# Zeroing of the Moe spill rows moved into stage 1, the Pool rstd slot shifted, and the TensorE chunk loop unrolled

A Trainium2 kernel in raw Bass, reviewed for correctness before it was run.

## The reference

~~~python
import numpy as np
import jax
import jax.numpy as jnp
def _softmax(x, axis=-1):
    return jax.nn.softmax(x, axis=axis)
def _gelu(x):
    return jax.nn.gelu(x, approximate=True)
def _silu(x):
    return jax.nn.silu(x)
def _sigmoid(x):
    return jax.nn.sigmoid(x)
def _layernorm(x, axis=-1, eps=1e-05):
    m = jnp.mean(x, axis=axis, keepdims=True)
    v = jnp.var(x, axis=axis, keepdims=True)
    return (x - m) / jnp.sqrt(v + eps)
def _scatter_add(tgt, idx, src, axis=0):
    return tgt.at[idx].add(src)
def _segment_sum(src, seg, n):
    return jax.ops.segment_sum(src, seg, n)
kernel_name = 'mk_prb_d1_jaxref_r4_4b6281'
def setup_inputs(seed: int=0):
    np.random.seed(seed)
    _w = jnp.asarray
    def _L0_attn_setup():
        import jax, jax.numpy as jnp
        import numpy as np
        D_MODEL, D_STATE, D_CONV, EXPAND = (512, 16, 4, 2)
        D_INNER = EXPAND * D_MODEL
        DT_RANK = -(-D_MODEL // 16)
        B_SZ, L = (2, 256)
        def _mamba_forward(hidden_states, in_proj_w, conv_w, conv_b, x_proj_w, dt_proj_w, dt_proj_b, A, D, out_proj_w):
            proj = jnp.einsum('bld,ed->ble', hidden_states, in_proj_w)
            x, gate = jnp.split(proj, 2, axis=-1)
            xc = x.transpose(0, 2, 1)
            xc = jax.lax.conv_general_dilated(xc, conv_w[:, None, :], window_strides=(1,), padding=[(D_CONV - 1, 0)], feature_group_count=D_INNER, dimension_numbers=('NCH', 'OIH', 'NCH'))
            xc = jax.nn.silu(xc + conv_b[None, :, None])
            xt = xc.transpose(0, 2, 1)
            ssm = jnp.einsum('bld,ed->ble', xt, x_proj_w)
            ts, Bm, Cm = jnp.split(ssm, [DT_RANK, DT_RANK + D_STATE], axis=-1)
            dt = jnp.einsum('blr,dr->bld', ts, dt_proj_w)
            dt = jax.nn.softplus(dt + dt_proj_b)
            def step(state, inp):
                dt_t, x_t, B_t, C_t = inp
                dA = jnp.exp(dt_t[..., None] * A)
                dBx = dt_t[..., None] * B_t[:, None, :] * x_t[..., None]
                state = state * dA + dBx
                y = jnp.einsum('bds,bs->bd', state, C_t)
                return (state, y)
            xs = (dt.transpose(1, 0, 2), xt.transpose(1, 0, 2), Bm.transpose(1, 0, 2), Cm.transpose(1, 0, 2))
            state0 = jnp.zeros((hidden_states.shape[0], D_INNER, D_STATE), jnp.float32)
            _, ys = jax.lax.scan(step, state0, xs)
            y = ys.transpose(1, 0, 2) + xt * D
            y = y * jax.nn.silu(gate)
            return jnp.einsum('bld,ed->ble', y, out_proj_w)
        key = jax.random.key(seed)
        ks = jax.random.split(key, 10)
        s = 0.02
        return {'hidden_states': jax.random.normal(ks[0], (B_SZ, L, D_MODEL), jnp.float32), 'in_proj_w': jax.random.normal(ks[1], (2 * D_INNER, D_MODEL), jnp.float32) * s, 'conv_w': jax.random.normal(ks[2], (D_INNER, D_CONV), jnp.float32) * 0.1, 'conv_b': jax.random.normal(ks[3], (D_INNER,), jnp.float32) * 0.1, 'x_proj_w': jax.random.normal(ks[4], (DT_RANK + 2 * D_STATE, D_INNER), jnp.float32) * s, 'dt_proj_w': jax.random.normal(ks[5], (D_INNER, DT_RANK), jnp.float32) * s, 'dt_proj_b': jax.random.normal(ks[6], (D_INNER,), jnp.float32) * 0.1 - 4.0, 'A': -jax.random.uniform(ks[7], (D_INNER, D_STATE), jnp.float32, 1.0, 16.0), 'D': jnp.ones((D_INNER,), jnp.float32), 'out_proj_w': jax.random.normal(ks[8], (D_MODEL, D_INNER), jnp.float32) * s}
    _L0_attn_in = _L0_attn_setup()
    def _L0_ffn_setup():
        import jax, jax.numpy as jnp
        import numpy as np
        E, K, H, I = (64, 6, 512, 352)
        NS = 2
        IS = NS * I
        CAP = 64
        T_TOKENS = (1, 256)
        SCALE = 0.02
        def _moe_infer(x, gate_w, w_gate, w_up, w_down):
            T = x.shape[0]
            TK = T * K
            logits = x @ gate_w.T
            scores = jax.nn.softmax(logits, axis=-1)
            topk_w, topk_i = jax.lax.top_k(scores, K)
            flat_i = topk_i.reshape(-1)
            flat_w = topk_w.reshape(-1)
            token_ids = jnp.arange(TK, dtype=jnp.int32) // K
            order = jnp.argsort(flat_i)
            sorted_e = flat_i[order]
            counts = jnp.bincount(flat_i, length=E)
            starts = jnp.concatenate([jnp.zeros((1,), counts.dtype), jnp.cumsum(counts)[:-1]])
            pos_sorted = jnp.arange(TK) - starts[sorted_e]
            pos = jnp.zeros((TK,), jnp.int32).at[order].set(pos_sorted.astype(jnp.int32))
            valid = pos < CAP
            slot = jnp.where(valid, pos, CAP)
            buf = jnp.zeros((E, CAP + 1, H), x.dtype).at[flat_i, slot].set(x[token_ids])
            g = jnp.einsum('ech,ehi->eci', buf, w_gate)
            u = jnp.einsum('ech,ehi->eci', buf, w_up)
            y = jnp.einsum('eci,eih->ech', jax.nn.silu(g) * u, w_down)
            out_slots = y[flat_i, slot] * (flat_w * valid)[:, None]
            return out_slots.reshape(T, K, H).sum(axis=1)
        key = jax.random.key(seed)
        ks = jax.random.split(key, 8)
        f32 = jnp.float32
        return {'hidden_states': jax.random.normal(ks[0], (*T_TOKENS, H), f32), 'gate_w': jax.random.normal(ks[1], (E, H), f32) * SCALE, 'w_gate': jax.random.normal(ks[2], (E, H, I), f32) * SCALE, 'w_up': jax.random.normal(ks[3], (E, H, I), f32) * SCALE, 'w_down': jax.random.normal(ks[4], (E, I, H), f32) * SCALE, 'sw_gate': jax.random.normal(ks[5], (H, IS), f32) * SCALE, 'sw_up': jax.random.normal(ks[6], (H, IS), f32) * SCALE, 'sw_down': jax.random.normal(ks[7], (IS, H), f32) * SCALE}
    _L0_ffn_in = _L0_ffn_setup()
    _d = {'L0_attn_hidden_states': _L0_attn_in['hidden_states'], 'L0_attn_in_proj_w': _L0_attn_in['in_proj_w'], 'L0_attn_conv_w': _L0_attn_in['conv_w'], 'L0_attn_conv_b': _L0_attn_in['conv_b'], 'L0_attn_x_proj_w': _L0_attn_in['x_proj_w'], 'L0_attn_dt_proj_w': _L0_attn_in['dt_proj_w'], 'L0_attn_dt_proj_b': _L0_attn_in['dt_proj_b'], 'L0_attn_A': _L0_attn_in['A'], 'L0_attn_D': _L0_attn_in['D'], 'L0_attn_out_proj_w': _L0_attn_in['out_proj_w'], 'L0_ffn_gate_w': _L0_ffn_in['gate_w'], 'L0_ffn_w_gate': _L0_ffn_in['w_gate'], 'L0_ffn_w_up': _L0_ffn_in['w_up'], 'L0_ffn_w_down': _L0_ffn_in['w_down'], 'L0_ffn_sw_gate': _L0_ffn_in['sw_gate'], 'L0_ffn_sw_up': _L0_ffn_in['sw_up'], 'L0_ffn_sw_down': _L0_ffn_in['sw_down']}
    _x0 = _d['L0_attn_hidden_states']
    _d['L0_attn_hidden_states'] = jax.random.normal(jax.random.fold_in(jax.random.key(seed), 1), (1, 2048, 512), dtype=_x0.dtype)
    del _x0
    return _d
def reference(L0_attn_hidden_states, L0_attn_in_proj_w, L0_attn_conv_w, L0_attn_conv_b, L0_attn_x_proj_w, L0_attn_dt_proj_w, L0_attn_dt_proj_b, L0_attn_A, L0_attn_D, L0_attn_out_proj_w, L0_ffn_gate_w, L0_ffn_w_gate, L0_ffn_w_up, L0_ffn_w_down, L0_ffn_sw_gate, L0_ffn_sw_up, L0_ffn_sw_down):
    def _L0_attn_ref(hidden_states, in_proj_w, conv_w, conv_b, x_proj_w, dt_proj_w, dt_proj_b, A, D, out_proj_w):
        import jax, jax.numpy as jnp
        import numpy as np
        D_MODEL, D_STATE, D_CONV, EXPAND = (512, 16, 4, 2)
        D_INNER = EXPAND * D_MODEL
        DT_RANK = -(-D_MODEL // 16)
        B_SZ, L = (2, 256)
        def _mamba_forward(hidden_states, in_proj_w, conv_w, conv_b, x_proj_w, dt_proj_w, dt_proj_b, A, D, out_proj_w):
            proj = jnp.einsum('bld,ed->ble', hidden_states, in_proj_w)
            x, gate = jnp.split(proj, 2, axis=-1)
            xc = x.transpose(0, 2, 1)
            xc = jax.lax.conv_general_dilated(xc, conv_w[:, None, :], window_strides=(1,), padding=[(D_CONV - 1, 0)], feature_group_count=D_INNER, dimension_numbers=('NCH', 'OIH', 'NCH'))
            xc = jax.nn.silu(xc + conv_b[None, :, None])
            xt = xc.transpose(0, 2, 1)
            ssm = jnp.einsum('bld,ed->ble', xt, x_proj_w)
            ts, Bm, Cm = jnp.split(ssm, [DT_RANK, DT_RANK + D_STATE], axis=-1)
            dt = jnp.einsum('blr,dr->bld', ts, dt_proj_w)
            dt = jax.nn.softplus(dt + dt_proj_b)
            def step(state, inp):
                dt_t, x_t, B_t, C_t = inp
                dA = jnp.exp(dt_t[..., None] * A)
                dBx = dt_t[..., None] * B_t[:, None, :] * x_t[..., None]
                state = state * dA + dBx
                y = jnp.einsum('bds,bs->bd', state, C_t)
                return (state, y)
            xs = (dt.transpose(1, 0, 2), xt.transpose(1, 0, 2), Bm.transpose(1, 0, 2), Cm.transpose(1, 0, 2))
            state0 = jnp.zeros((hidden_states.shape[0], D_INNER, D_STATE), jnp.float32)
            _, ys = jax.lax.scan(step, state0, xs)
            y = ys.transpose(1, 0, 2) + xt * D
            y = y * jax.nn.silu(gate)
            return jnp.einsum('bld,ed->ble', y, out_proj_w)
        return _mamba_forward(hidden_states, in_proj_w, conv_w, conv_b, x_proj_w, dt_proj_w, dt_proj_b, A, D, out_proj_w)
    def _L0_ffn_ref(hidden_states, gate_w, w_gate, w_up, w_down, sw_gate, sw_up, sw_down):
        import jax, jax.numpy as jnp
        import numpy as np
        E, K, H, I = (64, 6, 512, 352)
        NS = 2
        IS = NS * I
        CAP = 64
        T_TOKENS = (1, 256)
        SCALE = 0.02
        def _moe_infer(x, gate_w, w_gate, w_up, w_down):
            T = x.shape[0]
            TK = T * K
            logits = x @ gate_w.T
            scores = jax.nn.softmax(logits, axis=-1)
            topk_w, topk_i = jax.lax.top_k(scores, K)
            flat_i = topk_i.reshape(-1)
            flat_w = topk_w.reshape(-1)
            token_ids = jnp.arange(TK, dtype=jnp.int32) // K
            order = jnp.argsort(flat_i)
            sorted_e = flat_i[order]
            counts = jnp.bincount(flat_i, length=E)
            starts = jnp.concatenate([jnp.zeros((1,), counts.dtype), jnp.cumsum(counts)[:-1]])
            pos_sorted = jnp.arange(TK) - starts[sorted_e]
            pos = jnp.zeros((TK,), jnp.int32).at[order].set(pos_sorted.astype(jnp.int32))
            valid = pos < CAP
            slot = jnp.where(valid, pos, CAP)
            buf = jnp.zeros((E, CAP + 1, H), x.dtype).at[flat_i, slot].set(x[token_ids])
            g = jnp.einsum('ech,ehi->eci', buf, w_gate)
            u = jnp.einsum('ech,ehi->eci', buf, w_up)
            y = jnp.einsum('eci,eih->ech', jax.nn.silu(g) * u, w_down)
            out_slots = y[flat_i, slot] * (flat_w * valid)[:, None]
            return out_slots.reshape(T, K, H).sum(axis=1)
        orig_shape = hidden_states.shape
        x = hidden_states.reshape(-1, orig_shape[-1])
        y = _moe_infer(x, gate_w, w_gate, w_up, w_down).reshape(orig_shape)
        shared = jax.nn.silu(hidden_states @ sw_gate) * (hidden_states @ sw_up) @ sw_down
        return y + shared
    x = L0_attn_hidden_states
    xn = _layernorm(x, axis=-1)
    x = x + _L0_attn_ref(xn, L0_attn_in_proj_w, L0_attn_conv_w, L0_attn_conv_b, L0_attn_x_proj_w, L0_attn_dt_proj_w, L0_attn_dt_proj_b, L0_attn_A, L0_attn_D, L0_attn_out_proj_w) + _L0_ffn_ref(xn, L0_ffn_gate_w, L0_ffn_w_gate, L0_ffn_w_up, L0_ffn_w_down, L0_ffn_sw_gate, L0_ffn_sw_up, L0_ffn_sw_down)
    return x
_drawn_inputs = setup_inputs
def setup_inputs(seed=0):
    import zlib
    import numpy as np
    out = dict(_drawn_inputs(seed))
    spreads = {'L0_attn_D': (1.0, 0.2)}
    factors = {}
    for name, (base, spread) in spreads.items():
        noise = np.random.default_rng([zlib.crc32(name.encode()), seed]).standard_normal(out[name].shape)
        drawn = base * np.exp(spread * noise) if base else spread * noise
        out[name] = jnp.asarray(drawn.astype(out[name].dtype))
    for name, factor in factors.items():
        out[name] = (out[name] * factor).astype(out[name].dtype)
    return out
~~~

## The kernel before

This version passed the check below.

Parts that the change does not touch are left out, as marked.

~~~python
from contextlib import ExitStack
import concourse.bass as bass
from concourse import mybir
F32 = mybir.dt.float32
I32 = mybir.dt.int32
U32 = mybir.dt.uint32
F32R = mybir.dt.float32r
ALU = mybir.AluOpType
ACT = mybir.ActivationFunctionType
AX = mybir.AxisListType.X
P = 128
T, H = 2048, 512
KH = H // P
CH = 512
NCH = T // CH
TJ = CH // P
DI, NS, RANK, TAPS = 1024, 16, 32, 4
ND = DI // P
STEPS = NCH * ND
E, TOPK, CAP, I = 64, 6, 64, 352
NP = E // 2
ISH = 704
NI = (ISH + P - 1) // P
ITAIL = ISH - (NI - 1) * P
IK = [(0, 128), (128, 128), (256, 96)]
XS = H + E
ROWS = T + CAP
GS = 2
NG = NS // GS
EPS = 1e-5
HD = P // 2
NB = 4
DB = P // NB
NM = NS // NB
JD = 4
BTC = JD * NS
GATHER_AT, SCATTER_AT = 0, 4
DT_AT, GATE_AT, HH_AT = 1, 3, 5
WEIGHT_AT, SOFTPLUS_AT, SILU_AT, DT_COPY_AT, DIAG_AT = 2, 3, 4, 5, 6
X_LO_AT, X_HI_AT = 4, 5
NBUF = 4
assert NP == STEPS
def stage1(nc, io, keep):
    with ExitStack() as ctx:
        def sb(name, shape, dt=F32):
            return ctx.enter_context(nc.sbuf_tensor(name, shape, dt))
        def ps(name, shape):
            return ctx.enter_context(nc.psum_tensor(name, shape, F32))
        def sem(name):
            return ctx.enter_context(nc.semaphore(name))
# ... lines 51 to 76 left out
        with ExitStack() as own:
            eioi = own.enter_context(nc.sbuf_tensor("expert_iota_i", [P, TJ, E], I32))
# ... lines 79 to 84 left out
        eq = tile_in.wu[:, :, :, :].rearrange("p a k i -> p (a k i)")[:, 0:TOPK * TJ * E].rearrange("p (k n) -> p k n", k=TOPK)
        wu_flat = tile_in.wu[:, :, :, :].rearrange("p a k i -> p (a k i)")
        zl0, r0 = (wu_flat[:, TOPK * TJ * E + n * CH:TOPK * TJ * E + (n + 1) * CH] for n in range(2))
        val = sb("rank_if_chosen", [P, TJ, E])
        V = sb("rank_candidates", [E, CAP + CH])
        lst = sb("slot_rank", [E, CAP])
        lt1 = sb("slot_tmp1", [E, CAP])
        lt2 = sb("slot_tmp2", [E, CAP])
        lidx = sb("slot_token", [E, CAP])
        lid2 = sb("slot_token_pairs", [NP, 2 * CAP])
        lid2s = sb("slot_token_sums", [NP, 2 * CAP])
        xr = sb("conv_in", [P, ND, CH + TAPS - 1])
        xt = sb("conv_out", [P, ND, CH])
# ... lines 98 to 109 left out
        s_var, s_rstd, s_xn = sem("var_ready"), sem("rstd_ready"), sem("xn_ready")
        s_xT, s_xnT = sem("xT_in_psum"), sem("xnT_ready")
        s_lps, s_lT, s_lg = sem("logitsT_in_psum"), sem("logitsT_ready"), sem("logits_in_psum")
        s_sh, s_ex, s_sc = sem("shift_ready"), sem("exp_ready"), sem("scores_ready")
        s_val, s_vps, s_V, s_list = sem("rank_ready"), sem("rankT_in_psum"), sem("rankT_ready"), sem("chunk_searched")
        s_in, s_acc, s_conv, s_xt = sem("in_proj_in_psum"), sem("conv_first_tap"), sem("conv_done"), sem("conv_out_ready")
        s_sps, s_ssm = sem("ssm_in_psum"), sem("ssm_ready")
        s_xns, s_xts, s_bcs = sem("xn_stored"), sem("xt_stored"), sem("bc_stored")
        s_whi, s_wlo, s_xhi, s_xlo = (sem(f"{n}_in_ready") for n in ("w_hi", "w_lo", "x_hi", "x_lo"))
        s_win = [sem(f"w_in_loaded{n}") for n in range(3)]
        s_zps, s_sz, s_szs = sem("gate_in_psum"), sem("silu_gate_ready"), [sem(f"silu_gate_stored{b}") for b in range(2)]
        s_z, s_zd = sem("zeros_set"), sem("zeros_stored")
        s_dve, s_halo = sem("vector_chain"), sem("halo_moved")
        s_dt0ps, s_z0, s_dt0, s_spread = sem("first_dt_in_psum"), sem("first_softplus_parts"), sem("first_dt_ready"), sem("first_dt_spread")
        s_lid, s_lps2, s_idx = sem("lists_ready"), sem("lists_in_psum"), sem("lists_stored")
        s_xTs, s_btps, s_bt = sem("xnT_stored"), sem("BT_in_psum"), sem("BT_ready")
        order = [("x", 0), ("x", 1)]
        for d in range(2, ND):
            order += [("x", d)] + ([("gate", d - 2)] if d - 2 < ND // 2 else [])
        order += [("gate", d) for d in range(ND // 2, ND)]
        w_cut = (0, ND // 2, ND + ND // 2, 2 * ND)
        RSTD_AT, RANKS_TURN, X_TURN, SEARCHES, PER_CHUNK = 11, 12, 12, CAP // 16, (T // P) // (NCH - 1)
        bank = {tile: n % 2 for n, tile in enumerate(order)}
        XT_CUT = 5
        xt_v = io["xt_d"][0:STEPS].rearrange("(c d) p t -> c p d t", d=ND)
        xn_v = io["xn_d"][0:T, :].rearrange("(c j p) h -> c p j h", p=P, j=TJ)
        block = ctx.enter_context(nc.Block())
        @block.sync
        def _(sp):
            def load_x(c):
                if c > 0:
                    sp.wait_ge(s_x, 16 * c)
                sp.dma_start(x[:, TJ * c:TJ * c + TJ, :], io["x"][c * CH:(c + 1) * CH, :].rearrange("(j p) h -> p j h", p=P)).then_inc(s_x, 16)
            load_x(0)
            sp.dma_start(wgate[:, :, :], io["w_router"]).then_inc(s_w, 16)
            sp.dma_start(wxp[:, :, :], io["w_x_proj"]).then_inc(s_w, 16)
            sp.dma_start(cw[:, :, :], io["conv_w"]).then_inc(s_w, 16)
# ... lines 147 to 151 left out
            sp.wait_ge(s_z, 1)
            sp.dma_start(io["xn_d"][T:ROWS, :], zero[0:CAP, :]).then_inc(s_zd, 16)
            def clear_sums(n):
                rows = slice(n * P, (n + 1) * P)
                for a in range(2):
                    sp.dma_start(io["moe"][a * ROWS:(a + 1) * ROWS, :][rows, :], zero[:, 0:H]).then_inc(s_zd, 16)
            def store_gates(c, tiles):
                for d in tiles:
                    sp.wait_ge(s_sz, ND * c + d + 1)
                    sp.dma_start(io["sz_d"][ND * c + d], sz[:, d % 2, :]).then_inc(s_szs[d % 2], 16)
            for c in range(NCH):
                sp.wait_ge(s_xnT, c + 1)
                sp.dma_start(io["xnT_d"][c], xnT[:, :, :]).then_inc(s_xTs, 16)
                store_gates(c, range(1))
                sp.wait_ge(s_sc, c + 1)
                sp.dma_start(xn_v[c], xs[:, :, :]).then_inc(s_xns, 16)
                store_gates(c, range(1, ND // 2))
# ... lines 169 to 178 left out
                for h in range(2):
                    for d in (ND // 2 + 2 * h, ND // 2 + 2 * h + 1):
                        store_gates(c, range(d, d + 1))
                        if c == NCH - 1:
                            sp.wait_ge(s_wlo, 2 * ND * c + X_TURN)
                            for a in range(2 * (d - ND // 2), 2 * (d - ND // 2) + 2):
                                keep["load_C"](sp, 0, a)
# ... lines 186 to 211 left out
            for b in range(2):
                sp.wait_ge(s_szs[b], 16 * STEPS // 2)
            sp.wait_ge(s_zd, 16 * (1 + 2 * T // P))
            sp.wait_ge(s_xns, 16 * NCH)
            sp.wait_ge(s_xts, 32 * NCH)
# ... lines 217 to 219 left out
        def _(pool):
# ... lines 221 to 227 left out
            pool.iota(tioi[:, :], [[-P, NCH * TJ]], base=T, channel_multiplier=-1).then_inc(s_const, 1)
            pool.iota(sioi[:, :], [[1, CAP]], base=0, channel_multiplier=0).then_inc(s_const, 1)
            pool.memset(BT[:, NCH * BTC:], 0.0).then_inc(keep["s_sel"], 1)
            pool.wait_ge(s_const, 1)
# ... lines 232 to 243 left out
            def first_diagonals(k):
                pool.wait_ge(s_bt, 1)
                pool.wait_ge(s_xn, 2 * TJ)
                pool.tensor_tensor(diag[:, k, :].rearrange("p (a r) -> p a r", a=ND), sel[:, :].unsqueeze(1).to_broadcast([P, ND, HD]),
                                   BT[:, k * ND:k * ND + ND].unsqueeze(2).to_broadcast([P, ND, HD]), ALU.mult).then_inc(keep["s_diag"], 1)
            def first_dt():
                pool.wait_ge(s_z0, 4)
# ... lines 251 to 256 left out
            rstds(0)
            pool.tensor_tensor(sel[:, :], ident[:, 0:P // 2], ident[:, P // 2:P], ALU.add).then_inc(keep["s_sel"], 1)
            pool.wait_ge(keep["s_sel"], 2)
            pool.tensor_tensor(sel4[:, :], sel[:, 0:DB], sel[:, DB:HD], ALU.add).then_inc(keep["s_sel"], 1)
            for c in range(NCH):
                for n in range(2 * ND):
                    w_lo(c, n)
                    if c < NCH - 1 and n == RSTD_AT:
                        rstds(c + 1)
                    if c == NCH - 1 and n == 1:
                        first_dt()
                    if c == NCH - 1 and 2 <= n < 2 + ND:
                        first_diagonals(n - 2)
                if c < NCH - 1:
                    x_lo(c + 1)
        @block.vector
        def _(dve):
            dve.memset(xr[:, :, CH:CH + TAPS - 1], 0.0).then_inc(s_conv, ND)
            dve.memset(V[:, :], 0.0).then_inc(s_dve, 1)
            dve.wait_ge(s_const, 4)
            dve.tensor_copy(eio[:, :, :], eioi[:, :, :]).then_inc(s_dve, 1)
            dve.tensor_copy(tio[:, :], tioi[:, :]).then_inc(s_dve, 1)
            dve.tensor_copy(sio[:, :], sioi[:, :]).then_inc(s_dve, 1)
            done = [4]
            def chain(ins):
                done[0] += 1
                return ins.then_inc(s_dve, 1)
            def settled():
                dve.wait_ge(s_dve, done[0])
            def ln_stats(c):
                dve.wait_ge(s_x, 16 * c + 16)
# ... lines 288 to 315 left out
            def scores(c):
# ... lines 317 to 320 left out
                settled()
                dve.tensor_tensor(xs[:, :, H:XS], ex[:, :, :], rs[:, :].unsqueeze(2).to_broadcast([P, TJ, E]), ALU.mult).then_inc(s_sc, 1)
                dve.wait_ge(s_sc, c + 1)
                for j in range(TJ):
                    chain(dve.max(m8[:, j, :], xs[:, j, H:XS]))
# ... lines 326 to 341 left out
            def search(c, part):
# ... lines 343 to 350 left out
                if part == SEARCHES - 1 and c < NCH - 1:
                    settled()
                    dve.tensor_copy(V[:, 0:CAP], lst[:, :]).then_inc(s_list, 1)
            settled()
            ln_stats(0)
# ... lines 356 to 393 left out
            settled()
            dve.tensor_copy(lid2[:, 0:CAP], lidx[0:NP, :]).then_inc(s_lid, 1)
            dve.tensor_copy(lid2[:, CAP:2 * CAP], lidx[NP:E, :]).then_inc(s_lid, 1)
            dve.tensor_copy(lid2s[:, 0:CAP], lidx[0:NP, :]).then_inc(s_lid, 1)
            dve.tensor_scalar(lid2s[:, CAP:2 * CAP], lidx[NP:E, :], float(ROWS), None, ALU.add).then_inc(s_lid, 1)
            dve.wait_ge(s_lps2, 1)
            dve.tensor_copy(gidx[:, 0:NP], pL_gather).then_inc(s_idx, 1)
# ... lines 401 to 405 left out
        def _(act):
# ... lines 407 to 416 left out
            def take_xT(c):
                act.wait_ge(s_xT, c + 1)
                if c > 0:
                    act.wait_ge(s_xTs, 16 * c)
# ... lines 421 to 437 left out
            def take_V(c):
                act.wait_ge(s_vps, c + 1)
                if c > 0:
                    act.wait_ge(s_list, c)
                act.activation(V[:, CAP:], pV, ACT.Copy).then_inc(s_V, 1)
            def take_BT(c):
                act.wait_ge(s_btps, c + 1)
# ... lines 445 to 509 left out
        def _(pe):
            pe.wait_ge(s_ident, 2)
            def turn_x(c):
# ... lines 513 to 516 left out
                for j in range(TJ):
                    pe.wait_ge(s_xn, TJ * c + (j + 1))
                    for k in range(KH):
                        ins = pe.transpose(pT[:, k, j * P:(j + 1) * P], xs[:, j, k * P:(k + 1) * P], ident[:, :])
                ins.then_inc(s_xT, 1)
            def token_halves(c, w, src, kinds, s_each, s_done):
                for k in range(kinds):
# ... lines 524 to 596 left out
def stages2and3(nc, io, keep):
    with ExitStack() as ctx:
        def sb(name, shape, dt=F32):
            return ctx.enter_context(nc.sbuf_tensor(name, shape, dt))
        def ps(name, shape):
            return ctx.enter_context(nc.psum_tensor(name, shape, F32))
        def sem(name):
            return ctx.enter_context(nc.semaphore(name))
# ... lines 605 to 607 left out
        wdt, ts, xa = tile_in.wdt, tile_in.ts, tile_in.xa
        s_par, s_xa, s_wdt, s_diag, s_C = keep["s_par"], tile_in.s_xa, tile_in.s_wdt, keep["s_diag"], keep["s_C"]
        wg, wu, s_wg, s_wu = tile_in.wg, tile_in.wu, tile_in.s_wg, tile_in.s_wu
        gb, yo, si = (keep[n] for n in ("gated", "expert_y", "scatter_rows"))
        s_gst, s_sc = keep["s_gst"], keep["s_sc"]
        wd = sb("w_down_pair", [P, 2, len(IK), H])
        rows2 = sb("step_rows", [P, 2 * TJ, CH])
# ... lines 615 to 617 left out
        with ExitStack() as own:
            dtr1 = own.enter_context(nc.sbuf_tensor("dt_blocks_odd", [P, NB, CH], F32))
            dA = own.enter_context(nc.sbuf_tensor("dA", [P, NBUF, GS, CH], F32))
        wparts1 = sb("shared_w_parts_odd", [P, 2 * 2, KH, P], F32R)
        dtr, wparts, dtx = [keep["dtr0"], dtr1], [keep["wparts0"], wparts1], keep["dtx"][:, :]
        kparts = sb("out_operand_parts", [P, 2 * 4, CH], F32R)
        hb = sb("state", [P, NBUF, GS, CH])
        hc = [sb("h_times_C", [P, NB, GS, CH])[:, :, :, :], Cb[:, ND:, :].rearrange("p (b s) t -> p b s t", s=GS)]
        carry = sb("state_carry", [P, ND + STEPS, NS])
        xg = sb("tokens_of_pair", [P, XS])
        sg = sb("sigmoid_g", [P, I])
        hh = sb("expert_h", [P, I])
        wsc = sb("score_of_slot", [P, STEPS + 2])
        gi = sb("gather_rows", [P, 2], I32)
        pB = ps("p_dBx", [P, 2, GS * CH])
        pY = ps("p_y", [P, CH])
        pG, pU = ps("p_g", [P, CH]), ps("p_u", [P, CH])
        pM = ps("p_dt", [P, CH])
        s_wd = sem("w_down_loaded")
        s_xg = sem("tokens_gathered")
        s_yz = sem("zero_rows_set")
        s_gi, s_si = sem("gather_rows_set"), sem("scatter_rows_set")
        s_dtps, s_za, s_zr, s_ze, s_zl, s_dt, s_dtc = (
            sem("dt_in_psum"), sem("dt_abs_ready"), sem("dt_relu_ready"), sem("dt_exp_ready"), sem("dt_ln_ready"),
            sem("dt_ready"), sem("dt_copied"))
        s_dtr = [sem(f"dt_block{b}_loaded") for b in range(NB)]
        s_dtx, s_dxTps, s_dxT = sem("dtx_ready"), sem("dtxT_in_psum"), [sem(f"dtxT_ready{h}") for h in range(2)]
        s_bps, s_dA, s_scan, s_hc, s_sum, s_cry = (sem("dBx_in_psum"), sem("dA_ready"), sem("scan_done"), sem("hc_ready"),
                                                   sem("hc_summed"), sem("carry_saved"))
        s_se, s_hg = sem("sigmoid_parts"), sem("silu_g_ready")
        s_xTps, s_xT, s_gps, s_ups, s_sg, s_hh, s_hTps, s_hT, s_yps, s_yo = (
            sem("tokensT_in_psum"), sem("tokensT_ready"),
            sem("expert_g_in_psum"), sem("expert_u_in_psum"), sem("sigmoid_g_ready"), sem("h_ready"), sem("hT_in_psum"), sem("hT_ready"),
            sem("expert_y_in_psum"), sem("expert_y_ready"))
        s_past = sem("wait_passed2")
        s_sz, s_xD, s_g, s_c0 = sem("silu_gate_loaded"), sem("x_times_D_ready"), sem("gated_ready"), sem("buffers_cleared")
        CLEARED = 7
        shared = [w[:, :, :, :].rearrange("p a k i -> p (a k i)").rearrange("p (k i) -> p k i", i=ISH) for w in (wg, wu)]
        xT = xc = keep["C"]
        xp = [keep["x_parts"][:, KH * n:KH * n + KH, :] for n in range(2)]
# ... lines 658 to 663 left out
        pGs, pUs = ([pB[:, b, n * CH:(n + 1) * CH] for b in range(2)] for n in range(2))
        pO = [pY, pG, pU, pM]
        rows = [min(P, ISH - m * P) for m in range(NI)]
        NK = ND + NI
# ... lines 668 to 680 left out
        x_v = io["x"].rearrange(tok, p=P, j=TJ)
        ma_v, mb_v = (io["moe"][a * ROWS:a * ROWS + T, :].rearrange(tok, p=P, j=TJ) for a in range(2))
        out_v = io["out"].rearrange("(c j p) h -> c j p h", p=P, j=TJ)
        g_v = io["g_d"][1:STEPS + 1].rearrange("(c d) p t -> c p d t", d=ND)
        block = ctx.enter_context(nc.Block())
        @block.sync
        def _(sp):
# ... lines 688 to 700 left out
            for i in range(STEPS):
# ... lines 702 to 705 left out
                else:
                    sp.sem_inc(s_wdt, 32)
                sp.wait_ge(s_gps, i + 2)
                if i + 1 < STEPS:
                    tile_in.load_gate(sp, i + 1)
                else:
                    sp.dma_start(wg[:, :, :, :].rearrange("p a k i -> p (a k i)"), io["sw_gate"]).then_inc(s_w3[0], 16)
                sp.wait_ge(s_hc, NG * ND * c + 5)
                if c + 1 < NCH:
# ... lines 715 to 722 left out
                sp.dma_start(io["g_d"][i], gb[:, 1 - i % 2, :]).then_inc(s_gst, 16)
                sp.wait_ge(s_ups, i + 2)
                if i + 1 < STEPS:
                    tile_in.load_up(sp, i + 1)
                else:
                    sp.dma_start(wu[:, :, :, :].rearrange("p a k i -> p (a k i)"), io["sw_up"]).then_inc(s_w3[1], 16)
                sp.wait_ge(s_sum, 2 * i + 3)
                if i + 2 < STEPS:
# ... lines 731 to 748 left out
            for b in range(NB):
                sp.wait_ge(s_dtr[b], 16 * NB * STEPS)
            sp.wait_ge(s_sc, 16 * (STEPS + 4))
            for b in range(2):
                sp.sem_inc(s_st[b], 16)
# ... lines 754 to 774 left out
        def _(pool):
# ... lines 776 to 781 left out
                                        bass.IndirectOffsetOnAxis(ap=gi[:, u:u + 1].bitcast(U32), axis=0)).then_inc(s_xg, 16)
            def scatter_rows(n, u):
                pool.wait_ge(s_sc, 16 * n + 16)
                pool.tensor_copy(si[:, u:u + 1], sidx[:, n - 1:n] if isinstance(n, int) else sidx[:, bass.ds(n - 1, 1)]).then_inc(s_si, 1)
            def scatter(n, u):
                pool.wait_ge(s_yo, n + 1)
                pool.wait_ge(s_sc, 16 * n + 32)
                pool.wait_ge(s_si, n + 1)
                pool.sem_inc(s_past, 1)
                pool.indirect_dma_start(io["moe"], bass.IndirectOffsetOnAxis(ap=si[:, u:u + 1].bitcast(U32), axis=0),
                                        yo[:, u, :], None, compute_op=ALU.add).then_inc(s_sc, 16)
            gather_rows(0, 0)
            gather(0, 0)
            for t in (hh[:, :], wsc[:, :], sz):
                pool.memset(t, 0.0).then_inc(s_c0, 1)
            pool.memset(yo[:, :, :], 0.0).then_inc(s_yz, 1)
            pool.iota(si[:, :], [[0, 2]], base=T, channel_multiplier=1).then_inc(s_si, 1)
            pool.wait_ge(s_yz, 1)
            for a in range(2):
                pool.dma_start(io["moe"][a * ROWS + T:(a + 1) * ROWS, :], yo[0:CAP, 0, :]).then_inc(s_sc, 16)
            with pool.Fori(0, NCH // 2) as cc:
                for cp in range(2):
                    c = 2 * cc + cp
                    with pool.Fori(0, ND // 2) as j:
                        for u in range(2):
                            i = ND * c + (2 * j + u)
                            pool.wait_ge(s_C, 32 * ND * c + 32 * ND)
                            for g in range(NG):
                                m, b, q = g // NB, g % NB, g % NBUF
                                if g == GATHER_AT:
                                    gather_rows(i + 1, 1 - u)
                                if g == SCATTER_AT:
                                    scatter_rows(i + 1, 1 - u)
                                pool.wait_ge(s_sum, 2 * i + (m + 1))
                                pool.wait_ge(s_scan, NG * i + (g + 5))
                                pool.tensor_tensor(hc[m][:, b, :, :], hb[:, q, :, :],
                                                   Cb[:, NM * cp + GS * m:NM * cp + GS * m + GS, :], ALU.mult).then_inc(s_hc, 1)
                                if g == GATHER_AT:
                                    pool.wait_ge(s_xT, i + 1)
                                    gather(i + 1, 1 - u)
                                if g == SCATTER_AT:
# ... lines 823 to 826 left out
            pool.sem_inc(s_base, 1)
            with pool.Fori(0, NCH) as c:
                pool.wait_ge(s_xc, 48 * c + 48)
                pool.wait_ge(s_gu, NI * c + 1)
# ... lines 831 to 838 left out
        def _(dve):
            dve.sem_inc(s_scan, 4)
            for t in (carry[:, :, :], hb[:, :, :, CH - 1], pY[:, :], pG[:, :]):
                dve.memset(t, 0.0).then_inc(s_c0, 1)
            dve.wait_ge(s_par, 48)
# ... lines 844 to 862 left out
            for c in range(NCH):
                with dve.Fori(0, ND // 2) as j:
                    for u in range(2):
                        i = ND * c + (2 * j + u)
                        for g in range(NG):
# ... lines 868 to 887 left out
                            if g == HH_AT:
                                dve.wait_ge(s_sg, i + 1)
                                dve.wait_ge(s_hTps, i + 1)
                                dve.tensor_tensor(hh[:, :], sg[:, :], pG[:, 0:I], ALU.mult).then_inc(s_hg, 1)
                            if g == HH_AT + 1:
                                dve.wait_ge(s_ups, i + 2)
                                dve.wait_ge(s_hg, i + 1)
                                dve.tensor_tensor(hh[:, :], hh[:, :], pU[:, 0:I], ALU.mult).then_inc(s_hh, 1)
            dve.sem_inc(s_res, 1)
            dve.sem_inc(s_hs, 2)
# ... lines 898 to 936 left out
        def _(act):
# ... lines 938 to 959 left out
            def take_dtxT(n, part, used):
# ... lines 961 to 963 left out
                own = slice(part * HD, part * HD + HD)
                act.activation(dtxT.rearrange("p (j d) -> p j d", j=JD)[:, :, own],
                               pM[:, :].rearrange("p (j d) -> p j d", j=JD)[:, :, own], ACT.Copy).then_inc(s_dxT[part], 1)
            def weight_outputs(n, u):
                col = wsc[:, n:n + 1] if isinstance(n, int) else wsc[:, bass.ds(n, 1)]
                act.wait_ge(s_yps, n + 1)
                act.wait_ge(s_sc, 16 * n + 16)
                act.activation(yo[:, u, :], pG[:, :], ACT.Copy, scale=col).then_inc(s_yo, 1)
            def take_hT(n):
                act.wait_ge(s_hTps, n + 1)
                act.activation(rows2[:, 7, 0:len(IK) * P], pU[:, 0:len(IK) * P], ACT.Copy).then_inc(s_hT, 1)
            for s_first in (s_za, s_zr, s_ze, s_zl, s_dtc):
                act.sem_inc(s_first, 1)
            take_dtxT(0, 0, None)
            act.wait_ge(s_c0, CLEARED)
            act.wait_ge(s_sc, 32)
            def steps(c, cp, j):
                    for u in range(2):
                        i = ND * c + (2 * j + u)
                        d = 2 * j + u
                        for g in range(NG):
                            q, b = g % NBUF, g % NB
                            row, at = (i + (ND - 1), g + NG - NBUF) if g < NBUF else (i + ND, g - NBUF)
                            act.wait_ge(s_scan, NG * i + (g + 1))
                            act.activation(carry[:, bass.ds(row, 1), GS * at:GS * at + GS].rearrange("p a b -> p (a b)"),
                                           hb[:, q, :, CH - 1], ACT.Copy).then_inc(s_cry, 1)
                            if g < NB:
                                act.wait_ge(s_dtr[g], 16 * NB * i + 16 * NB)
                            for s in range(GS):
                                ins = act.activation(dA[:, q, s, :], dtr[u][:, b, :], ACT.Exp,
                                                     scale=A[:, bass.ds(d, 1), GS * g + s:GS * g + s + 1].rearrange("p a b -> p (a b)"))
# ... lines 995 to 1001 left out
                            if g == WEIGHT_AT:
                                weight_outputs(i, u)
                                act.wait_ge(s_xTps, i + 1)
                                for a in range(2):
                                    r = slice(CAP * a, CAP * a + CAP)
                                    act.activation(wsc[r, bass.ds(i + 2, 1)], xg[r, bass.ds(i + (H + NP * a), 1)], ACT.Copy)
                                act.activation(rows2[:, 6, :], pU[:, :], ACT.Copy).then_inc(s_xT, 1)
                            if g == SOFTPLUS_AT:
                                softplus_parts(i + 1, d + 1)
# ... lines 1011 to 1013 left out
                            if g == SILU_AT:
                                act.wait_ge(s_gps, i + 2)
                                act.activation(sg[:, :], pG[:, 0:I], ACT.Exp, scale=-1.0).then_inc(s_se, 1)
                            if g == SILU_AT + 1:
                                take_hT(i)
# ... lines 1019 to 1026 left out
                            if g == DIAG_AT and c < NCH - 1:
                                for a in range(ND):
                                    ins = act.activation(
                                        diag[:, bass.ds(d + ND * (1 - cp), 1), a * HD:a * HD + HD].rearrange("p x r -> p (x r)"), sel[:, :],
                                        ACT.Copy, scale=BT[:, bass.ds(BTC * c + (BTC + ND * d + a), 1)])
                                ins.then_inc(s_diag, 1)
                            if g == NG - 1:
                                take_dtxT(i + 1, 0, NG * i + 7)
# ... lines 1035 to 1087 left out
        def _(pe):
# ... lines 1089 to 1092 left out
            pe.wait_ge(keep["s_sel"], 3)
            def dt_proj(n):
                pe.wait_ge(s_wdt, 32 * n + 32)
                pe.matmul(pM[:, :], wdt[:, :], ts[:, :], start=True, stop=True).then_inc(s_dtps, 1)
            def tokens_T(n):
                pe.wait_ge(s_xg, 16 * n + 16)
                xgk = xg[:, 0:H].rearrange("s (p k) -> s k p", k=KH)
                for k in range(KH):
                    ins = pe.transpose(pU[:, k * P:(k + 1) * P], xgk[:, k, :], ident[:, :])
                ins.then_inc(s_xTps, 1)
            def dtx_T(n):
                pe.wait_ge(s_dtx, n + 1)
                pe.wait_ge(s_dtc, n + 1)
                for j in range(JD):
                    ins = pe.transpose(pM[:, j * P:(j + 1) * P], dtx[:, j * P:(j + 1) * P], ident[:, :])
                ins.then_inc(s_dxTps, 1)
            def gate_or_up(pX, w, ks, s_done):
                for k in ks:
                    for a in range(2):
# ... lines 1112 to 1115 left out
            def transpose_h(n):
                pe.wait_ge(s_hh, n + 1)
                for m, (at, k) in enumerate(IK):
                    ins = pe.transpose(pU[0:k, m * P:(m + 1) * P], hh[:, at:at + k], ident[:, :])
                ins.then_inc(s_hTps, 1)
            def down(n):
                pe.wait_ge(s_hT, n + 1)
                pe.wait_ge(s_wd, 16 * len(IK) * (n + 1))
                for m, (at, k) in enumerate(IK):
                    for a in range(2):
                        r = slice(CAP * a, CAP * a + CAP)
                        ins = pe.matmul(pG[r, :], hT[0:k, m, r], wd[0:k, a, m, :], start=m == 0, stop=m == len(IK) - 1)
                ins.then_inc(s_yps, 1)
            def dBx(i, cp, g):
                pe.wait_ge(s_scan, NG * i + (g + 3))
                pe.sem_inc(s_past, 1)
                m, b = g // NB, g % NB
                out = pB[:, g % 2, :].rearrange("p (i j r s) -> p i j s r", i=2, j=JD, s=GS)
                for j in range(JD):
                    for half in range(2):
                        k = slice(HD * half, HD * half + HD)
                        for p in range(NB):
                            at = (p % 2 * NM + GS * m) * HD
                            ins = pe.matmul(out[DB * p:DB * p + DB, half, j, :, :], dtxT[k, j * P + DB * b:j * P + DB * b + DB],
                                            diag[k, ND * cp + 2 * j + p // 2, at:at + GS * HD].rearrange("k (s r) -> k s r", s=GS),
                                            start=True, stop=True)
                ins.then_inc(s_bps, 1)
            def skip(i):
                pe.wait_ge(s_g, i + 1)
                pe.wait_ge(s_xD, i + 1)
                for b in range(NB):
                    own = slice(DB * b, DB * b + DB)
                    pe.matmul(pY[own, :], ident[:, own], xD, start=True, stop=False, skip_group_check=True)
            def sum_states(i, m, steps_ago):
                pe.wait_ge(s_hc, NG * i + (NB * m + 8 - NG * steps_ago))
                for s in range(GS):
                    for b in range(NB):
                        ins = pe.matmul(pY[DB * b:DB * b + DB, :], sel4[:, :], hc[m][:, b, s, :],
                                        start=False, stop=m == 1 and s == GS - 1, skip_group_check=True)
                ins.then_inc(s_sum, 1)
            pe.sem_inc(s_dtps, 1)
            dtx_T(0)
            pe.wait_ge(s_c0, CLEARED)
            with pe.Fori(0, NCH // 2) as cc:
                for cp in range(2):
                    c = 2 * cc + cp
                    with pe.Fori(0, ND) as d:
                        i = ND * c + d
                        pe.wait_ge(s_diag, ND * c + ND)
                        pe.wait_ge(s_dxT[0], i + 1)
                        dBx(i, cp, 0)
                        pe.wait_ge(s_hh, i + 1)
                        tokens_T(i)
                        pe.wait_ge(s_dxT[1], i + 1)
                        dt_proj(i + 1)
                        dBx(i, cp, 1)
                        pe.wait_ge(s_xT, i + 1)
                        pe.wait_ge(s_yo, i + 1)
                        pe.wait_ge(s_wg, 16 * i + 16)
                        gate_or_up(pG, wg, range(KH), s_gps)
                        dBx(i, cp, 2)
                        sum_states(i, 1, 1)
                        transpose_h(i)
                        dBx(i, cp, 3)
                        pe.wait_ge(s_hT, i + 1)
                        pe.wait_ge(s_wu, 16 * i + 16)
                        gate_or_up(pU, wu, range(KH // 2), s_ups)
                        dBx(i, cp, 4)
                        gate_or_up(pU, wu, range(KH // 2, KH), s_ups)
                        dtx_T(i + 1)
                        dBx(i, cp, 5)
                        skip(i)
                        dBx(i, cp, 6)
                        sum_states(i, 0, 0)
                        dBx(i, cp, 7)
                        pe.wait_ge(s_hg, i + 1)
                        down(i)
            pe.sem_inc(s_kused, 2)
            def shared_tile(c, m):
                n = rows[m]
                pe.wait_ge(s_hs, NI * c + (m + 1))
                for a, pX in enumerate((pGs, pUs)):
                    pe.wait_ge(s_wlo, 2 * NI * c + (2 * m + a + 1))
                    pe.sem_inc(s_past, 1)
                    parts = [(w, x, k) for w, x in ((1, 0), (0, 1), (0, 0)) for k in range(KH)]
                    for at, (w, x, k) in enumerate(parts):
                        ins = pe.matmul(pX[m % 2][0:n, :], w_parts(w, m, a)[:, k, :], xp[x][:, k, :],
                                        start=at == 0, stop=at == len(parts) - 1)
                ins.then_inc(s_gu, 1)
            def out_tiles(c):
                pe.wait_ge(s_res, TJ * c + 1)
                for k in range(NK):
# ... lines 1208 to 1218 left out
            shared_tile(0, 0)
            sum_states(STEPS, 1, 1)
            transpose_h(STEPS)
            pe.wait_ge(s_scan, NG * STEPS + 4)
            shared_tile(0, 1)
            pe.wait_ge(s_yo, STEPS + 1)
            down(STEPS)
            for m in range(2, NI):
                shared_tile(0, m)
            pe.wait_ge(s_g, STEPS + 1)
            pe.wait_ge(s_yo, STEPS + 2)
            pe.wait_ge(s_dxT[0], STEPS + 1)
            out_tiles(0)
            with pe.Fori(1, NCH) as c:
                pe.wait_ge(s_xlo, KH * c + KH)
                pe.sem_inc(s_past, 1)
# ... lines 1235 to 1237 left out
class TileInputs:
    def __init__(self, nc, io, ctx):
        sb = lambda name, shape: ctx.enter_context(nc.sbuf_tensor(name, shape, F32))
# ... lines 1241 to 1246 left out
        self.s_wg = ctx.enter_context(nc.semaphore("w_gate_loaded"))
        self.s_wu = ctx.enter_context(nc.semaphore("w_up_loaded"))
        self.s_xa = ctx.enter_context(nc.semaphore("xt_for_dtx_loaded"))
        self.s_wdt = ctx.enter_context(nc.semaphore("dt_operands_loaded"))
    def load_xa(self, sp, i):
        sp.dma_start(self.xa[:, i % 2, :], self.io["xt_d"][i]).then_inc(self.s_xa, 16)
    def load_gate(self, sp, i):
        sp.dma_start(self.wg[:, :, :, :], self.io["w_gate"].rearrange("n a (p k) i -> n p a k i", k=KH)[i]).then_inc(self.s_wg, 16)
    def load_up(self, sp, i):
        sp.dma_start(self.wu[:, :, :, :], self.io["w_up"].rearrange("n a (p k) i -> n p a k i", k=KH)[i]).then_inc(self.s_wu, 16)
    def load_dt(self, sp, i):
        sp.dma_start(self.wdt[:, :], self.io["w_dt"][i % ND]).then_inc(self.s_wdt, 16)
        sp.dma_start(self.ts[:, :], self.io["ts_d"][i // ND]).then_inc(self.s_wdt, 16)
def layer_kernel(nc, io):
    with ExitStack() as ctx:
        sb = lambda name, shape, dt=F32: ctx.enter_context(nc.sbuf_tensor(name, shape, dt))
        sem = lambda name: ctx.enter_context(nc.semaphore(name))
        with ExitStack() as own:
            dtr0 = own.enter_context(nc.sbuf_tensor("dt_blocks_even", [P, NB, CH], F32))
            diag = own.enter_context(nc.sbuf_tensor("B_diagonals", [P, 2 * ND, CH], F32))
# ... lines 1267 to 1304 left out
        with ExitStack() as first:
            keep["ssm"] = first.enter_context(nc.sbuf_tensor("x_proj_out", [2 * E, CH // 2], F32))
# ... lines 1307 to 1313 left out
def kernel(**inputs):
# ... lines 1315 to 1344 left out
    io = {k: nc.dram_tensor(f"in_{k}", a.shape, F32, kind="ExternalInput").ap() for k, a in arrays.items()}
    for name, shape in (("xn_d", (ROWS, XS)), ("moe", (2 * ROWS, H)), ("xt_d", (STEPS, P, CH)), ("sz_d", (STEPS, P, CH)),
                        ("g_d", (STEPS + 1, P, CH)), ("bc_d", (2 * NS, T)), ("ts_d", (NCH, RANK, CH)),
                        ("xnT_d", (NCH, P, KH, CH))):
        io[name] = nc.dram_tensor(name, shape, F32, kind="Internal").ap()
    io["out"] = nc.dram_tensor("out", (T, H), F32, kind="ExternalOutput").ap()
# ... lines 1351 to 1354 left out
~~~

## The change

The spare rows at the end of both halves of `moe` are now zeroed at the end of stage 1, by copying rows that are already cleared. Stage 2 then no longer has to memset `yo`, store it and hold ScalarE on `s_sc` before its first step. GpSimd computes the next chunk's reciprocal deviations one weight tile later, so `w_lo(c, 12)` is not held up behind them. The TensorE step loop is written out per chunk, so the chunk number is a constant in every wait.

~~~diff
--- before.py
+++ after.py
@@ -127,9 +127,9 @@
         for d in range(2, ND):
             order += [("x", d)] + ([("gate", d - 2)] if d - 2 < ND // 2 else [])
         order += [("gate", d) for d in range(ND // 2, ND)]
         w_cut = (0, ND // 2, ND + ND // 2, 2 * ND)
-        RSTD_AT, RANKS_TURN, X_TURN, SEARCHES, PER_CHUNK = 11, 12, 12, CAP // 16, (T // P) // (NCH - 1)
+        RSTD_AT, RANKS_TURN, X_TURN, SEARCHES, PER_CHUNK = 12, 12, 12, CAP // 16, (T // P) // (NCH - 1)
         bank = {tile: n % 2 for n, tile in enumerate(order)}
         XT_CUT = 5
         xt_v = io["xt_d"][0:STEPS].rearrange("(c d) p t -> c p d t", d=ND)
         xn_v = io["xn_d"][0:T, :].rearrange("(c j p) h -> c p j h", p=P, j=TJ)
@@ -268,8 +268,12 @@
                     if c == NCH - 1 and 2 <= n < 2 + ND:
                         first_diagonals(n - 2)
                 if c < NCH - 1:
                     x_lo(c + 1)
+            pool.wait_ge(s_zd, 16 * (1 + 2 * T // P))
+            for a in range(2):
+                pool.dma_start(io["moe"][a * ROWS + T:(a + 1) * ROWS, :], io["moe"][a * ROWS:a * ROWS + CAP, :]).then_inc(keep["s_sc"], 16)
+                pool.wait_ge(keep["s_sc"], 16 * a + 16)
         @block.vector
         def _(dve):
             dve.memset(xr[:, :, CH:CH + TAPS - 1], 0.0).then_inc(s_conv, ND)
             dve.memset(V[:, :], 0.0).then_inc(s_dve, 1)
@@ -634,9 +638,8 @@
         pG, pU = ps("p_g", [P, CH]), ps("p_u", [P, CH])
         pM = ps("p_dt", [P, CH])
         s_wd = sem("w_down_loaded")
         s_xg = sem("tokens_gathered")
-        s_yz = sem("zero_rows_set")
         s_gi, s_si = sem("gather_rows_set"), sem("scatter_rows_set")
         s_dtps, s_za, s_zr, s_ze, s_zl, s_dt, s_dtc = (
             sem("dt_in_psum"), sem("dt_abs_ready"), sem("dt_relu_ready"), sem("dt_exp_ready"), sem("dt_ln_ready"),
             sem("dt_ready"), sem("dt_copied"))
@@ -793,13 +796,9 @@
             gather_rows(0, 0)
             gather(0, 0)
             for t in (hh[:, :], wsc[:, :], sz):
                 pool.memset(t, 0.0).then_inc(s_c0, 1)
-            pool.memset(yo[:, :, :], 0.0).then_inc(s_yz, 1)
             pool.iota(si[:, :], [[0, 2]], base=T, channel_multiplier=1).then_inc(s_si, 1)
-            pool.wait_ge(s_yz, 1)
-            for a in range(2):
-                pool.dma_start(io["moe"][a * ROWS + T:(a + 1) * ROWS, :], yo[0:CAP, 0, :]).then_inc(s_sc, 16)
             with pool.Fori(0, NCH // 2) as cc:
                 for cp in range(2):
                     c = 2 * cc + cp
                     with pool.Fori(0, ND // 2) as j:
@@ -975,9 +974,8 @@
             for s_first in (s_za, s_zr, s_ze, s_zl, s_dtc):
                 act.sem_inc(s_first, 1)
             take_dtxT(0, 0, None)
             act.wait_ge(s_c0, CLEARED)
-            act.wait_ge(s_sc, 32)
             def steps(c, cp, j):
                     for u in range(2):
                         i = ND * c + (2 * j + u)
                         d = 2 * j + u
@@ -1155,42 +1153,41 @@
                 ins.then_inc(s_sum, 1)
             pe.sem_inc(s_dtps, 1)
             dtx_T(0)
             pe.wait_ge(s_c0, CLEARED)
-            with pe.Fori(0, NCH // 2) as cc:
-                for cp in range(2):
-                    c = 2 * cc + cp
-                    with pe.Fori(0, ND) as d:
-                        i = ND * c + d
-                        pe.wait_ge(s_diag, ND * c + ND)
-                        pe.wait_ge(s_dxT[0], i + 1)
-                        dBx(i, cp, 0)
-                        pe.wait_ge(s_hh, i + 1)
-                        tokens_T(i)
-                        pe.wait_ge(s_dxT[1], i + 1)
-                        dt_proj(i + 1)
-                        dBx(i, cp, 1)
-                        pe.wait_ge(s_xT, i + 1)
-                        pe.wait_ge(s_yo, i + 1)
-                        pe.wait_ge(s_wg, 16 * i + 16)
-                        gate_or_up(pG, wg, range(KH), s_gps)
-                        dBx(i, cp, 2)
-                        sum_states(i, 1, 1)
-                        transpose_h(i)
-                        dBx(i, cp, 3)
-                        pe.wait_ge(s_hT, i + 1)
-                        pe.wait_ge(s_wu, 16 * i + 16)
-                        gate_or_up(pU, wu, range(KH // 2), s_ups)
-                        dBx(i, cp, 4)
-                        gate_or_up(pU, wu, range(KH // 2, KH), s_ups)
-                        dtx_T(i + 1)
-                        dBx(i, cp, 5)
-                        skip(i)
-                        dBx(i, cp, 6)
-                        sum_states(i, 0, 0)
-                        dBx(i, cp, 7)
-                        pe.wait_ge(s_hg, i + 1)
-                        down(i)
+            for c in range(NCH):
+                cp = c % 2
+                with pe.Fori(0, ND) as d:
+                    i = ND * c + d
+                    pe.wait_ge(s_diag, ND * c + ND)
+                    pe.wait_ge(s_dxT[0], i + 1)
+                    dBx(i, cp, 0)
+                    pe.wait_ge(s_hh, i + 1)
+                    tokens_T(i)
+                    pe.wait_ge(s_dxT[1], i + 1)
+                    dt_proj(i + 1)
+                    dBx(i, cp, 1)
+                    pe.wait_ge(s_xT, i + 1)
+                    pe.wait_ge(s_yo, i + 1)
+                    pe.wait_ge(s_wg, 16 * i + 16)
+                    gate_or_up(pG, wg, range(KH), s_gps)
+                    dBx(i, cp, 2)
+                    sum_states(i, 1, 1)
+                    transpose_h(i)
+                    dBx(i, cp, 3)
+                    pe.wait_ge(s_hT, i + 1)
+                    pe.wait_ge(s_wu, 16 * i + 16)
+                    gate_or_up(pU, wu, range(KH // 2), s_ups)
+                    dBx(i, cp, 4)
+                    gate_or_up(pU, wu, range(KH // 2, KH), s_ups)
+                    dtx_T(i + 1)
+                    dBx(i, cp, 5)
+                    skip(i)
+                    dBx(i, cp, 6)
+                    sum_states(i, 0, 0)
+                    dBx(i, cp, 7)
+                    pe.wait_ge(s_hg, i + 1)
+                    down(i)
             pe.sem_inc(s_kused, 2)
             def shared_tile(c, m):
                 n = rows[m]
                 pe.wait_ge(s_hs, NI * c + (m + 1))
~~~

## The check

The check is the build for the chip, then a run in the instruction-level simulator with its race detector on. The run must end, and the outputs must be finite and agree with the reference within bounds. The ways it can end:

A. it passes
B. a data race: two accesses to the same memory (SBUF, PSUM or DRAM) that nothing orders, a PSUM bank conflict among them
C. a semaphore race: a wait that different increments can meet, or an increment or clear that is not ordered with a wait and can change what the wait sees
D. deadlock or hang: instructions wait on each other for ever, whether the build finds the cycle, the simulator stops, or the run times out
E. NaN or inf turns up in an output or on the way
F. wrong values: finite, but they differ from the reference by more than the check allows
G. a read of memory that was never written or still holds another tile's data, or an access out of bounds
H. the build refuses the kernel: no space, an operand or instruction that the hardware rules do not allow, or a check of the builder such as low-precision accumulation
I. the chip stops the program with an error

## The review, before the run

**Zeroing the spare rows.** The new DMAs read `io["moe"][a * ROWS:a * ROWS + CAP, :]` and write `io["moe"][a * ROWS + T:(a + 1) * ROWS, :]`. With T = 2048 and ROWS = 2112, both are 64 x 512. For a = 0 the copy reads rows 0..63 and writes 2048..2111. For a = 1 it reads 2112..2175 and writes 4160..4223. Nothing overlaps and nothing runs out of bounds.

The source rows are written by `clear_sums` on the sync queue. GpSimd first waits for `16 * (1 + 2 * T // P)` = 528. That is one `xn_d` store plus 32 clears, the same full total that sync already waits for at its own end. A full total cannot be met by a subset of the DMAs, so the read follows every clear. This wait is GpSimd's last work in the stage, so no earlier GpSimd result is held back by it.

**`s_sc` counts.** Before, two DMAs in flight gave 32, and ScalarE waited for 32 first. Now each DMA is waited for separately (16, then 32), so the later `16 * n + 16` wait at n = 0 has only one increment that can meet it. The Trainium skill's page "DMA: Bandwidth & Descriptors" warns about in-flight DMAs sharing one semaphore, and this form avoids that case.
- `scatter(0)` needs 32, which is present.
- `weight_outputs(n)` needs scatter n-2 done: 32 + 16(n-1) = 16n + 16, which matches.
- The final wait `16 * (STEPS + 4)` equals 2 copies plus STEPS + 2 scatters, so the total is unchanged.

**`yo` without its memset.** `scatter(n, u)` waits for `s_yo >= n + 1`. `weight_outputs` writes all of `yo[:, u, :]` from `pG[:, :]`, 128 x 512, before that increment. For n = 0, `pG` and `wsc` are both cleared and covered by `CLEARED = 7` (three GpSimd and four VectorE memsets, neither set touched). The first `yo` is therefore 0 and finite. This matters because `si` starts at T + p, so partitions 64..127 point at rows 0..63 of the second half; adding zero there is harmless. No DMA reads `yo` early any more, so the removed `act.wait_ge(s_sc, 32)` has nothing left to protect.

**`si`.** The iota still precedes the first `scatter_rows` on GpSimd, as before. The dropped `s_yz` wait covered the memset ahead of the iota, never the iota itself.

**TensorE loop.** The trips are the same: 4 x 8 steps, `cp = c % 2`, `i = ND * c + d`. The order of `dBx`, `sum_states`, `gate_or_up` and `down` is unchanged, and so are the banks. The `s_diag` wait takes the values 8, 16, 24, 32 as before. VectorE already builds `ND * c + (2 * j + u)` from a Python `c`, so mixing an integer with a loop register is accepted elsewhere in this kernel.

**`RSTD_AT` 11 to 12.** This deserves the least trust, because the bodies of `w_lo`, `rstds` and the ScalarE loop are not shown. The chain is `w_lo(c, 12)`, then `rstds(c + 1)`, then normalised x, then `turn_x(c + 1)` at `X_TURN` = 12. It closes into a cycle if `w_lo(c, 12)` needs TensorE work past that turn, or if its high part is made after ScalarE's `take_xT(c + 1)`.

In `order`, tiles 0..11 include every x tile, and tile 12 is the first late gate. With two weight slots, tile 12's parts need only tile 10 finished, which precedes the turn. Splitting weights ahead of use also puts the high part before the take. The last chunk makes no `rstds` call, so the sync wait on `s_wlo` with `X_TURN` is unaffected. A later write of rstd adds no hazard, since `s_var` and `s_rstd` order it.

**Build.** `keep["s_sc"]` must exist before `stage1` runs. Its creation is not shown, but `keep` already carries `s_sel` and `s_diag` from stage 1 into stage 2. Removing `s_yz` leaves no visible use of it.

**Numerics.** No arithmetic changes.

Chances: A 0.85, B 0.03, C 0.02, D 0.05, E 0.01, F 0.01, G 0.01, H 0.02, I 0.00.

Forecast: A

## The result

The version passed the check. It also gave the right result on a Trainium2 chip.

## An earlier try

An earlier version of this change failed with a semaphore race:

~~~text
SemaphoreRace: Activation (I-6579) waits for semaphore $110 scattered >= 16, which can be met by Pool (I-3940) (incremented it to 16) and also by Pool (I-3941) (incremented it to 32): on hardware the wait may pass after either.
~~~

From that version to this one:

~~~diff
--- before.py
+++ after.py
@@ -263,18 +263,22 @@
                     w_lo(c, n)
                     if c < NCH - 1 and n == RSTD_AT:
                         rstds(c + 1)
                     if c == NCH - 1 and n == 1:
                         first_dt()
                     if c == NCH - 1 and 2 <= n < 2 + ND:
                         first_diagonals(n - 2)
                 if c < NCH - 1:
                     x_lo(c + 1)
+            pool.wait_ge(s_zd, 16 * (1 + 2 * T // P))
+            for a in range(2):
+                pool.dma_start(io["moe"][a * ROWS + T:(a + 1) * ROWS, :], io["moe"][a * ROWS:a * ROWS + CAP, :]).then_inc(keep["s_sc"], 16)
+                pool.wait_ge(keep["s_sc"], 16 * a + 16)
         @block.vector
         def _(dve):
             dve.memset(xr[:, :, CH:CH + TAPS - 1], 0.0).then_inc(s_conv, ND)
             dve.memset(V[:, :], 0.0).then_inc(s_dve, 1)
             dve.wait_ge(s_const, 4)
             dve.tensor_copy(eio[:, :, :], eioi[:, :, :]).then_inc(s_dve, 1)
             dve.tensor_copy(tio[:, :], tioi[:, :]).then_inc(s_dve, 1)
             dve.tensor_copy(sio[:, :], sioi[:, :]).then_inc(s_dve, 1)
             done = [4]
@@ -788,20 +792,18 @@
                 pool.wait_ge(s_si, n + 1)
                 pool.sem_inc(s_past, 1)
                 pool.indirect_dma_start(io["moe"], bass.IndirectOffsetOnAxis(ap=si[:, u:u + 1].bitcast(U32), axis=0),
                                         yo[:, u, :], None, compute_op=ALU.add).then_inc(s_sc, 16)
             gather_rows(0, 0)
             gather(0, 0)
             for t in (hh[:, :], wsc[:, :], sz):
                 pool.memset(t, 0.0).then_inc(s_c0, 1)
             pool.iota(si[:, :], [[0, 2]], base=T, channel_multiplier=1).then_inc(s_si, 1)
-            for a in range(2):
-                pool.dma_start(io["moe"][a * ROWS + T:(a + 1) * ROWS, :], io["moe"][a * ROWS:a * ROWS + CAP, :]).then_inc(s_sc, 16)
             with pool.Fori(0, NCH // 2) as cc:
                 for cp in range(2):
                     c = 2 * cc + cp
                     with pool.Fori(0, ND // 2) as j:
                         for u in range(2):
                             i = ND * c + (2 * j + u)
                             pool.wait_ge(s_C, 32 * ND * c + 32 * ND)
                             for g in range(NG):
                                 m, b, q = g // NB, g % NB, g % NBUF
~~~

## Which parts matter

Each of these was run through the same check:

- the change without its part at lines 272 to 272 (from `@block.vector`) of the kernel before: deadlocked ("DeadlockException: Deadlock detected! / simulate(): machine quiescent with 6 timeline(s) still parked — deadlock: /   core 0 I-12295: parked on DeviceAcquire { device: Engine { engine: DVE, component: WAIT_STAGE }, role: OTHER, parts: DeviceParts { mask: 65535, mode: 0 } }")
- the change without its part at lines 1159 to 1192 (from `with pe.Fori(0, NCH // 2) as cc:`) of the kernel before: passed the check

## Why

**Semaphore `s_sc`, the riskiest place.** The first ScalarE wait on it is in `weight_outputs(0, 0)`: `act.wait_ge(s_sc, 16 * n + 16)` with n = 0 asks for 16. In the kernel before, two DMAs could be in flight, but ScalarE first passed `act.wait_ge(s_sc, 32)`, so the later wait for 16 was already settled.

The earlier try had dropped that wait and still issued both DMAs in stage 2 with nothing between them. It failed: semaphore `$110 scattered` at `>= 16` "can be met by Pool (I-3940) (incremented it to 16) and also by Pool (I-3941) (incremented it to 32)". The Trainium skill's page "DMA: Bandwidth & Descriptors" gives the reason: each engine of a DMA posts its own increment, so two DMAs in flight on one semaphore can fill a count together.

In this version `pool.wait_ge(keep["s_sc"], 16 * a + 16)` follows each DMA. The second DMA is issued only after the first has brought 16, so only the first can meet a wait for 16.

**The increments are needed, not only the zeros.** The run without the new stage 1 block deadlocked. In code order, ScalarE waits for 16 at `g == WEIGHT_AT` (2) of trip 0, before the `activation` that increments `s_yo`. The other shown increments of `s_sc` are the scatters. On GpSimd, trip 0 has `scatter_rows(i + 1, 1 - u)` at g = 4, which asks for 32. `scatter(0)` itself asks for `s_yo >= 1` and `s_sc >= 32`.

So ScalarE waits for a scatter, and the scatter waits for ScalarE's `s_yo`. VectorE is the engine the message names; the printed text does not say which wait I-12295 holds.

The totals agree: the 2 copies add the same 32 as the 2 stores they replace, so the final `16 * (STEPS + 4)` = 576 can still be met; it leaves 34 increments of 16 for the scatters, whose calls are partly left out.

**DRAM order.** The copies read rows 0..63 and 2112..2175, cleared by the sync queue. `pool.wait_ge(s_zd, 16 * (1 + 2 * T // P))` is 528, the full total of that semaphore. Scatter 0 targets rows 2048..2175, because `si` starts at T + p. That covers the first copy's destination and the second copy's source. `pool.wait_ge(s_sc, 16 * n + 32)` puts it after both copies. A total short of 528 would not by itself order every clear before the copy (not run).

**`yo` without its memset.** `weight_outputs` writes 128 x 512 of `yo[:, u, :]` before `s_yo`, and the scatter waits for `s_yo`. At n = 0 its inputs `pG` and `wsc` are cleared under `CLEARED`, whose seven memsets never included `yo`.

**TensorE loop.** The run that kept the old loop also passed, so the unrolling is not what correctness rests on. The trips, `cp` and `i` are the same in both forms.

**Not settled.** The earlier try lacked both the move into stage 1 and the waits between the copies; no run separates the two. `RSTD_AT` = 12 and the dropped memset have no run of their own. The bodies of `w_lo` and `rstds` are left out, so the order around `RSTD_AT` rests on the whole version passing. No times are shown.

## On a chip

This version did give the right result on a Trainium2 chip, so the values hold for the run made there; nothing shown covers other timings. How the increments of two DMAs on one semaphore land depends on timing; the check's race detector looks for that, as the earlier try shows, and for these two copies the code waits for `16 * a + 16` after each.

## The review in hindsight

The forecast was right. The step that decided it was the count on `s_sc`: "Now each DMA is waited for separately (16, then 32), so the later `16 * n + 16` wait at n = 0 has only one increment that can meet it." The earlier try failed at that semaphore and that value. The totals against `16 * (STEPS + 4)` were also right, and the run without the stage 1 block shows how much hangs on the two copies' increments.

One sentence is right for this version but gives only part of the reason: the removed `act.wait_ge(s_sc, 32)` "has nothing left to protect". The reason given there is `yo`. But the old wait also kept the later wait for 16 unambiguous, and the earlier try, which dropped it with both copies still issued in stage 2 and no wait between them, failed on that wait. The review had the pieces in its `s_sc` paragraph and did not join them here.

It put the least trust in `RSTD_AT`. The runs give that no support as the weak point; the earlier failure lay in `s_sc`.

## What to carry to other kernels

When a wait is removed because its buffer hazard is gone, check whether it also settled a later, lower wait on the same semaphore; here the old wait for 32 covered a later wait for 16. When two DMAs increment one semaphore and any engine waits for the first one's count, check what keeps the second's increments from meeting that wait: here a wait between the DMAs, in the kernel before an earlier wait for both. When DMAs that seed a semaphore are moved or removed, check that their increments are kept or that the waits are recounted: here, by the code, the first waits had nothing to meet them without the copies, and that run deadlocked.
